# A change to a kernel

A Trainium2 kernel in Tile. Each change is traced through the code before it is run; then its result is given, and at the end why.

## The inputs

From the reference program:

~~~python
kernel_name = 'mk_gnn_ffn_d4_gnn_r8_5af5a5'
~~~

The reference program's inputs, by name, type and shape:

~~~text
x: float32 [1250, 512]
src: int32 [20000]
dst: int32 [20000]
edge_attr_4: float32 [20000, 4]
L0_gnn_W: float32 [512, 512]
L0_gnn_b: float32 [512]
L0_ffn_gate_w: float32 [8, 512]
L0_ffn_gate_b: float32 [8]
L0_ffn_w1: float32 [8, 512, 2048]
L0_ffn_b1: float32 [8, 2048]
L0_ffn_w2: float32 [8, 2048, 512]
L0_ffn_b2: float32 [8, 512]
L1_gnn_W: float32 [512, 512]
L1_gnn_W_edge: float32 [4, 512]
L1_gnn_att_src: float32 [4, 128]
L1_gnn_att_dst: float32 [4, 128]
L1_gnn_att_edge: float32 [4, 128]
L1_gnn_bias: float32 [512]
L1_gnn_gamma: float32 [512]
L1_gnn_beta: float32 [512]
L1_ffn_Wr: float32 [512, 8]
L1_ffn_br: float32 [8]
L1_ffn_W1: float32 [8, 512, 256]
L1_ffn_b1: float32 [8, 256]
L1_ffn_W2: float32 [8, 256, 512]
L1_ffn_b2: float32 [8, 512]
L2_gnn_W1: float32 [512, 1024]
L2_gnn_att_src1: float32 [4, 256]
L2_gnn_att_dst1: float32 [4, 256]
L2_gnn_b1: float32 [1024]
L2_gnn_W2: float32 [1024, 1024]
L2_gnn_att_src2: float32 [4, 256]
L2_gnn_att_dst2: float32 [4, 256]
L2_gnn_b2: float32 [1024]
L2_gnn_fcW: float32 [1024, 512]
L2_gnn_fcb: float32 [512]
L2_ffn_gfc1_w: float32 [512, 512]
L2_ffn_gfc1_b: float32 [512]
L2_ffn_gfc2_w: float32 [8, 512]
L2_ffn_gfc2_b: float32 [8]
L2_ffn_W1: float32 [256, 512]
L2_ffn_b1: float32 [256]
L2_ffn_W2: float32 [512, 256]
L2_ffn_b2: float32 [512]
L2_ffn_ln_g: float32 [512]
L2_ffn_ln_b: float32 [512]
L2_ffn_tv_W1: float32 [8, 256, 512]
L2_ffn_tv_b1: float32 [8, 256]
L2_ffn_tv_W2: float32 [8, 512, 256]
L2_ffn_tv_b2: float32 [8, 512]
L2_ffn_tv_ln_g: float32 [8, 512]
L2_ffn_tv_ln_b: float32 [8, 512]
L3_gnn_W_self: float32 [512, 512]
L3_gnn_W_neigh: float32 [512, 512]
L3_gnn_bias: float32 [512]
L3_gnn_gamma: float32 [512]
L3_gnn_beta: float32 [512]
L3_ffn_W_router: float32 [512, 32]
L3_ffn_b_router: float32 [32]
L3_ffn_W_up: float32 [8, 512, 1365]
L3_ffn_b_up: float32 [8, 1365]
L3_ffn_W_down: float32 [32, 1365, 512]
L3_ffn_b_down: float32 [32, 512]
~~~

## The kernel

This version passes the check below. Parts that the changes do not touch are left out, as marked.

~~~python
from contextlib import ExitStack
from types import SimpleNamespace
import concourse.bass as bass
import concourse.tile as tile
from concourse import mybir
from concourse._compat import with_exitstack
from concourse.masks import make_identity
F32 = mybir.dt.float32
F16 = mybir.dt.float16
BF16 = mybir.dt.bfloat16
I32 = mybir.dt.int32
U32 = mybir.dt.uint32
U16 = mybir.dt.uint16
AF = mybir.ActivationFunctionType
OP = mybir.AluOpType
AX = mybir.AxisListType
ds = bass.ds
N = 1250
E = 20000
D = 512
P = 125
NT = N // P
EJ = E // P
GS = 512
NG = 50
# ... lines 26 to 31 left out
class Net:
    def __init__(self, ctx, tc, a):
        self.ctx, self.tc, self.nc, self.a = ctx, tc, tc.nc, a
# ... lines 35 to 45 left out
        self.iota_p = c.tile([128, 1], F32, name="iota_p")
        nc.gpsimd.iota(self.iota_p, pattern=[[0, 1]], base=0, channel_multiplier=1,
                       allow_small_or_imprecise_dtypes=True)
        self.ones = c.tile([128, 128], F32, name="ones")
        nc.vector.memset(self.ones, 1.0)
        self.X = c.tile([P, NT, D], F32, name="X")
# ... lines 52 to 57 left out
    def pool(self, ctx, name, bufs=1, side=None):
        return ctx.enter_context(self.tc.tile_pool(name=name, bufs=bufs, side=side, reuse_waits="tile"))
# ... lines 60 to 64 left out
    def weights(self, src, p, n, name, queue=None):
# ... lines 66 to 73 left out
        self.nc.gpsimd.dma_start(t, bass.AP(tensor=src.tensor, offset=src.offset, ap=[[0, 128], [1, n]]))
# ... lines 75 to 84 left out
        s = pool.tile(shape, F32, name=name + "_s")
# ... lines 86 to 91 left out
    def layernorm(self, pool, out, x, name):
        nc = self.nc
        st = pool.tile([P, NT, 6], F32, name=name + "_st")
        mv = pool.tile([P, NT, 2], F32, name=name + "_mv")
# ... lines 96 to 105 left out
        for i in range(NT):
            if i % 2:
                nc.scalar.activation(out[:, i, :], x[:, i, :], AF.Identity,
                                     bias=nmr[:, i:i + 1], scale=r[:, i:i + 1])
# ... lines 110 to 120 left out
    def normed(self, ctx, name, transposed=True):
# ... lines 122 to 129 left out
    def l0_gnn(self, done):
        nc, tc, a, X, ES, SI = self.nc, self.tc, self.a, self.X, self.ES, self.SI
        W1 = N + 1
        with ExitStack() as ctx:
            p = self.pool(ctx, "g0")
            q = self.pool(ctx, "g0q", bufs=2)
            S = p.tile([P, NT, W1], U16, name="S")
# ... lines 137 to 139 left out
            with ExitStack() as c2:
# ... lines 141 to 157 left out
                st = r.tile([P, NT, 6], F32, name="g0_st")
                mv = r.tile([P, NT, 2], F32, name="g0_mv")
# ... lines 160 to 187 left out
                def stats(i):
                    nc.vector.bn_stats(st[:, i, :], X[:, i, :])
                    nc.vector.bn_aggr(mv[:, i, :], st[:, i, :])
                def scales():
                    v = r.tile([P, NT], F32, name="g0_v")
                    nc.vector.tensor_scalar(v, mv[:, :, 1], EPS, None, OP.add)
                    self.rsqrt(r, rs, v, "g0")
                    nc.vector.tensor_tensor(nmr, mv[:, :, 0], rs, OP.mult)
                    nc.vector.tensor_scalar(nmr, nmr, -1.0, None, OP.mult)
                def projected(i):
                    xn = q.tile([P, D], F32, name="g0xn")
# ... lines 199 to 230 left out
            with ExitStack() as c2:
                r = self.pool(c2, "g0r", bufs=2)
                one = self.pool(c2, "g0d")
# ... lines 234 to 299 left out
        ps = self.bank(name + "_ps")
# ... lines 301 to 343 left out
    def gather(self, out, table, idx):
        self.nc.gpsimd.indirect_dma_start(out=out, out_offset=None, in_=table,
                                          in_offset=bass.IndirectOffsetOnAxis(ap=idx, axis=0))
    def scatter_add(self, table, idx, rows):
        self.nc.gpsimd.indirect_dma_start(out=table, out_offset=bass.IndirectOffsetOnAxis(ap=idx, axis=0),
                                          in_=rows, in_offset=None, compute_op=OP.add)
    def l0_start(self, ctx):
        nc, tc, a, X, ne = self.nc, self.tc, self.a, self.X, 8
        f = self.f0 = SimpleNamespace()
        f.xnd = tc.dram_tile([N, D + ne], F32, name="f0xn")
        f.xd = tc.dram_tile([N + 192, D], F32, name="f0x")
        f.norm = Norm(self, ctx, "f0n", side="right")
# ... lines 356 to 367 left out
        def done(i):
            xn = f.norm.tile(i, X[:, i, :])
            nc.gpsimd.dma_start(f.xnd[i * P:(i + 1) * P, 0:D], xn)
            nc.gpsimd.dma_start(f.xd[i * P:(i + 1) * P, :], X[:, i, :])
            f.norm.lagged(i, later)
        return done
    def l0_ffn(self, route, nxt):
        nc, tc, a, X = self.nc, self.tc, self.a, self.X
# ... lines 376 to 378 left out
        xnd, xd = self.f0.xnd, self.f0.xd
        with ExitStack() as ctx:
# ... lines 381 to 426 left out
            prepare, done = self.l1_start(nxt)
# ... lines 428 to 444 left out
            def gathered(e):
                xgs[e] = []
                for r, (r0, rn) in enumerate(rows):
                    xg = q3.tile([128, D + ne], F32, name=f"f0xg{r}")
                    self.gather(xg[:rn, :], xnd, gi[:rn, e, r:r + 1])
                    xgs[e].append(xg)
            def turned(e):
                xgt[e] = q.tile([128, 4, cap], F32, name="f0xgt")
                for k in range(4):
                    ps = self.bank("f0_ps")
                    for r, (r0, rn) in enumerate(rows):
                        nc.tensor.transpose(ps[:, r0:r0 + rn], xgs[e][r][:rn, k * 128:(k + 1) * 128],
                                            self.ident[:rn, :rn])
                    self.copy(xgt[e][:, k, :], ps[:, :cap])
            def up(e, c):
# ... lines 460 to 462 left out
                for f in range(4):
# ... lines 464 to 468 left out
                    nc.scalar.activation(ht[e][:, ft, :], ps[:, :cap], AF.Gelu, bias=b1[:, e, ft:ft + 1])
# ... lines 470 to 477 left out
            def finish(e):
                yt = q.tile([128, 4, cap], F32, name="f0yt")
                for d in range(4):
                    nc.scalar.activation(yt[:, d, :], acc[e][d][:, :cap], AF.Identity, bias=b2[:, e, d:d + 1])
                if e == ne - 1:
                    nc.scalar.activation(self.g1.norm.nmr[0:1, 0:1], yt[0:1, 3, 0:1], AF.Sqrt,
                                         bias=self.g1.norm.eps[0:1, :], scale=0.0)
                for r, (r0, rn) in enumerate(rows):
# ... lines 486 to 496 left out
            def taken():
                o = q.tile([128, nf, cap], F32, name="f0ht").rearrange("p f c -> p (f c)")
                o = o[:, :2 * N].rearrange("p (r n) -> p r n", r=2)
                for r, (r0, rn) in enumerate(rows):
                    nc.vector.tensor_scalar(o[:rn, r, :], self.iota[:rn, :], R[:rn, ne - 1, r, 0:1],
                                            R[:rn, ne - 1, r, 1:2], OP.is_equal, OP.mult)
# ... lines 503 to 507 left out
            turned(0)
            for e in range(ne):
# ... lines 510 to 517 left out
                if e + 1 < ne:
                    turned(e + 1)
# ... lines 520 to 525 left out
            own = taken()
            finish(ne - 1)
            for t in range(NT):
                ps = self.bank("f0_ps5")
                for r, (r0, rn) in enumerate(rows):
                    nc.tensor.matmul(ps[:P, :], lhsT=own[:rn, r, t * P:(t + 1) * P], rhs=last[r][:rn, :],
                                     start=r == 0, stop=r == 1)
                nc.vector.tensor_tensor(X[:, t, :], X[:, t, :], ps[:P, :], OP.add)
                done(t)
    def l1_start(self, ctx):
        nc, tc, a, X, ES = self.nc, self.tc, self.a, self.X, self.ES
        nh, ch = 4, 128
        f = self.g1 = SimpleNamespace()
        f.t1 = tc.dram_tile([N, nh * (ch + 1) + nh], F32, name="t1")
        p = f.p = self.pool(ctx, "g1", side="right")
# ... lines 541 to 545 left out
        f.ctx = ExitStack()
# ... lines 547 to 551 left out
        f.norm = Norm(self, f.ctx, "g1n", side="right", bufs=2)
# ... lines 553 to 602 left out
        def done(i):
            f.norm.tile(i, X[:, i, :])
            nc.vector.tensor_tensor(X[:, i, :], X[:, i, :], f.bet[:P, :], OP.add)
            f.norm.lagged(i, later)
            if i == NT - 1:
                AD, M = f.AM[:, :, 0:nh], f.AM[:, :, nh:]
                nc.vector.tensor_tensor(M, f.AS, AD, OP.add)
                nc.vector.tensor_tensor(M, M, f.al[:P].to_broadcast([P, NT, nh]), OP.add)
                nc.vector.scalar_tensor_tensor(M, M, 0.2, M, OP.mult, OP.max)
        return prepare, done
    def l1_gnn(self, nxt):
        nc, a, X = self.nc, self.a, self.X
# ... lines 615 to 621 left out
        done = self.l1_route(nxt)
        with ExitStack() as c2:
            q = self.pool(c2, "g1f")
            q2 = self.pool(c2, "g1f2", bufs=2)
# ... lines 626 to 636 left out
            O = self.f1.norm.xn
# ... lines 638 to 648 left out
            for i in range(NT):
                nc.vector.tensor_tensor(O[:, i, :], O[:, i, :], mu[:P, :], OP.add)
                sq = q2.tile([P, D], F32, name="g1sq")
                nc.scalar.activation(sq, O[:, i, :], AF.Square)
                nc.tensor.matmul(ps, lhsT=self.ones[:P, :], rhs=sq, start=i == 0, stop=i == NT - 1)
            row = q.tile([1, D], F32, name="g1row")
            nc.vector.tensor_copy(row, ps[0:1, :])
            ps = self.bank("g1_ps6")
            for b in range(4):
                nc.tensor.matmul(ps[:, b:b + 1], lhsT=row[:, b * 128:(b + 1) * 128], rhs=self.ones[0:1, 0:1],
# ... lines 659 to 668 left out
            nc.tensor.matmul(ps, lhsT=self.ones, rhs=dg.rearrange("p b n -> p (b n)"), start=True, stop=True)
            for i in range(NT):
                nc.vector.tensor_tensor(O[:, i, :], O[:, i, :], ps[:P, :], OP.mult)
                nc.vector.tensor_tensor(X[:, i, :], X[:, i, :], O[:, i, :], OP.add)
                done(i)
    def l1_route(self, ctx):
# ... lines 675 to 681 stand in the diff
        f.br = self.rowbc(p, a["L1_ffn_br"], ne, "f1br")
        f.logits = {}
        def later(i, xt):
            if not f.logits:
                f.logits[0] = self.bank("f1_ps")
            for k in range(4):
                nc.tensor.matmul(f.logits[0][:P, i * ne:(i + 1) * ne], lhsT=xt[:, k, :],
                                 rhs=f.wr[:, k, :], start=k == 0, stop=k == 3)
        xts = {}
        def done(i):
# ... lines 692 to 698 stand in the diff
                    later(j, xts.pop(j))
            if i == NT - 1:
# ... lines 701 to 721 stand in the diff
            nc.vector.memset(fl, 1.0)
            nc.vector.memset(fl[:, :, 0:1], 0.0)
            lg = p.tile([P, NT, ne], F32, name="f1lg")
            nc.vector.tensor_tensor(lg, self.f1.logits[0][:P, :NT * ne].rearrange("p (t e) -> p t e", t=NT),
                                    self.f1.br[:P, None, :].to_broadcast([P, NT, ne]), OP.add)
            m8 = p.tile([P, NT, 8], F32, name="f1m8")
# ... lines 728 to 731 left out
            i1 = p.tile([P, NT], F32, name="f1i1")
            nc.vector.tensor_copy(i1, i8[:, :, 0])
            mk = p.tile([P, ne, NT], F32, name="f1mk")
            nc.vector.tensor_tensor(mk, i1[:, None, :].to_broadcast([P, ne, NT]),
                                    self.iota[:P, :ne, None].to_broadcast([P, ne, NT]), OP.is_equal)
# ... lines 737 to 748 left out
            ni = p.tile([P, ne], I32, name="f1ni")
            nc.vector.tensor_copy(ni, n1)
            gi = p.tile([P, ne], I32, name="f1gi")
# ... lines 752 to 756 left out
            more = p.tile([1, 1], I32, name="f1more")
            nc.vector.tensor_scalar(more, gend[0:1, ne - 1:], float(nm), -float(nm), OP.max, OP.add)
            eg = p.tile([1, ng, ne], F32, name="f1eg")
            nc.vector.tensor_tensor(eg, self.iota[0:1, :ng, None].to_broadcast([1, ng, ne]),
                                    gend[0:1, None, :].to_broadcast([1, ng, ne]), OP.is_ge)
            es = p.tile([1, ng], F32, name="f1es")
            nc.vector.tensor_reduce(es, eg, AX.X, OP.add)
            nc.vector.tensor_scalar(es, es, float(ne - 1), None, OP.min)
            ei = p.tile([1, ng], I32, name="f1ei")
# ... lines 766 to 775 left out
            posi = p.tile([P, NT], I32, name="f1posi")
            nc.vector.tensor_copy(posi, pos)
            qi = p.tile([P, 2, NT], I32, name="f1qi")
            nc.vector.tensor_scalar(qi[:, 0], posi, 127, None, OP.bitwise_and)
            nc.vector.tensor_scalar(qi[:, 1], posi, 7, None, OP.logical_shift_right)
# ... lines 781 to 783 left out
            nc.vector.tensor_tensor(sl, self.iota[:P, None, :128].to_broadcast([P, NT, 128]),
                                    qf[:, 0, :, None].to_broadcast([P, NT, 128]), OP.is_equal)
            gr = p.tile([P, NT, ng], F32, name="f1gr")
            nc.vector.tensor_tensor(gr, self.iota[:P, None, :ng].to_broadcast([P, NT, ng]),
                                    qf[:, 1, :, None].to_broadcast([P, NT, ng]), OP.is_equal)
            gn16 = p.tile([P, NT, ng], F16, name="f1gn16")
            nc.vector.tensor_tensor(gn16, gr, nid[:, :, None].to_broadcast([P, NT, ng]), OP.mult)
            ps = self.bank("f1_ps5")
            for t in range(NT):
                nc.tensor.matmul(ps[:, :ng], lhsT=sl[:, t, :], rhs=gn16[:, t, :], start=t == 0, stop=t == NT - 1)
            node = p.tile([128, ng], I32, name="f1node")
            nc.vector.tensor_copy(node, ps[:, :ng])
            xg, xt, w, b, h = {}, {}, {}, {}, {}
            def fetched(g, w4, wst):
                xg[g] = w4.tile([128, D], F32, name="f1xg")
                self.gather(xg[g], xnd, node[:, g:g + 1])
                r = nc.sync.value_load(ei[0:1, g:g + 1], min_val=0, max_val=ne - 1)
                w[g] = wst.tile([128, 2048], F32, name="f1w", tag="w")[:, :4 * hid + 2 * D]
                nc.sync.dma_start(w[g], a["L1_ffn_w"][ds(r, 1), :, :].rearrange("o p n -> (o p) n"))
                b[g] = w4.tile([128, D + 2], F32, name="f1b")
                nc.sync.dma_start(b[g], a["L1_ffn_b"][ds(r, 1), :, :].rearrange("o p n -> (o p) n"))
            def turned(g):
                ps = self.bank("f1_ps2")
                for k in range(4):
                    nc.tensor.transpose(ps[:, k * 128:(k + 1) * 128], xg[g][:, k * 128:(k + 1) * 128], self.ident)
                xt[g] = q.tile([128, 4, 128], F32, name="f1xt")
                self.copy(xt[g].rearrange("p k n -> p (k n)"), ps)
            def up(g):
# ... lines 812 to 818 left out
                for f in range(2):
                    nc.scalar.activation(h[g][:, f, :], ps[:, f * 128:(f + 1) * 128], AF.Relu,
                                         bias=b[g][:, D + f:D + f + 1])
            def down(g):
                w2 = w[g][:, 4 * hid:4 * hid + 2 * D].rearrange("p (k n) -> p k n", k=2)
                ps = self.bank("f1_ps4")
                for f in range(2):
# ... lines 826 to 832 stand in the diff
            flag = nc.values_load(more[0:1, 0:1], engines=[E.PE, E.DVE, E.Activation, E.Pool, E.SP], min_val=0,
                                  max_val=ng - nm)
            with tc.If(flag != 0), ExitStack() as c2:
                wr = self.pool(c2, "f1r")
                for g in range(nm, ng):
                    fetched(g, wr, wr)
                    turned(g)
                    up(g)
                    down(g)
            turned(0)
            for g in range(nm):
                if g + 2 < nm:
                    fetched(g + 2, w4, self.wst)
                up(g)
# ... lines 847 to 858 stand in the diff
            ps = self.bank(name + "_ps")
            for i in range(cn // P):
                self.nc.tensor.transpose(ps[:n, i * P:(i + 1) * P], src[:, c0 // P + i, :], self.ident[:P, :P])
            self.copy(row[:, c0:c0 + cn], ps[:n, :cn])
        self.nc.gpsimd.dma_start(dst, row)
    def gat(self, HT, H, kt, wa, W, bias, name):
# ... lines 865 to 867 left out
        asd = tc.dram_tile([2 * nh, N], F32, name=name + "_as")
        qd = tc.dram_tile([2 * nh, N], F32, name=name + "_qd")
        dd = tc.dram_tile([2 * nh, N], F32, name=name + "_dd")
        with ExitStack() as ctx:
            p = self.pool(ctx, name)
            bc = p.tile([128, 2 * nh], F32, name=name + "_b")
            nc.gpsimd.dma_start(bc, bias)
# ... lines 875 to 882 left out
            qm = self.pool(ctx, name + "m", bufs=3)
            qt = self.pool(ctx, name + "t", bufs=7)
# ... lines 885 to 887 left out
            for k in range(kt):
                for c, (c0, cn) in enumerate(thirds):
                    nc.tensor.matmul(pss[c][:2 * nh, :cn], lhsT=wa[:, k, :], rhs=HT[:, k, c0:c0 + cn],
                                     start=k == 0, stop=k == kt - 1)
            for c, (c0, cn) in enumerate(thirds):
# ... lines 893 to 925 left out
            def turned(h0):
                q = Q[:, :, h0:h0 + 2, :]
                qr = wide(4, "_qr")
                for c0, cn in CHUNKS:
                    ps = self.bank(name + "_ps5")
                    for i in range(cn // P):
                        nc.tensor.transpose(ps[:4, i * P:(i + 1) * P],
                                            q[:, c0 // P + i].rearrange("p h j -> p (h j)"), self.ident[:P, :P])
                    nc.scalar.copy(qr[:, c0:c0 + cn], ps[:4, :cn])
                nc.sync.dma_start(qd[2 * h0:2 * h0 + 4, :], qr)
            def projected(hf, i0, i1):
                for i in range(i0, i1):
                    ps = self.bank(name + "_ps6")
                    for k in range(kt):
                        nc.tensor.matmul(ps[:P, :], lhsT=HT[:, k, i * P:(i + 1) * P], rhs=ws[hf][k // 4][:, k % 4, :],
# ... lines 941 to 952 left out
            turned(0)
# ... lines 954 to 959 left out
            def exponents(h, s):
                e = es[h, s] = wide(P, "_e")
                nc.vector.scalar_tensor_tensor(e, qb[h][0], A8[:, s, h:h + 1], qb[h][1], OP.add, OP.max)
                nc.scalar.activation(e, e, AF.Exp, bias=A2[:, s, h:h + 1])
# ... lines 964 to 966 left out
            def aggregated(h, s):
# ... lines 968 to 970 left out
                for f in range(2):
                    if f == 1 and (h, s) == steps[-1]:
                        last_reciprocals()
                    for c, (c0, cn) in enumerate(thirds):
# ... lines 975 to 983 left out
            def evacuated(h):
                for f in range(2):
                    for c, (c0, cn) in enumerate(thirds):
                        nc.scalar.copy(HT[:, 2 * h + f, c0:c0 + cn], accs[h][f][c][:, :cn])
            rec = {}
            def rows_out(h):
                row = wide(1, "_row")
                for c, (c0, cn) in enumerate(thirds):
# ... lines 992 to 994 left out
                    nc.scalar.activation(row[:, c0:c0 + cn], ps[0:1, :cn], AF.Identity, bias=tiny[0:1, :])
                nc.sync.dma_start(dd[h:h + 1, :], row)
# ... lines 997 to 1004 left out
            def divided(h):
                o = HT[:, 2 * h:2 * h + 2, :]
                nc.vector.tensor_tensor(o, o, rec[h][:, None, :].to_broadcast([128, 2, N]), OP.mult)
                for f in range(2):
                    nc.scalar.activation(o[:, f], o[:, f], AF.Relu, bias=bc[:, 2 * h + f:2 * h + f + 1])
# ... lines 1010 to 1020 left out
            def last_divided():
                h = nh - 1
                r = wide(128, "_rec")
                for c, (c0, cn) in enumerate(thirds):
# ... lines 1025 to 1027 left out
                for c, (c0, cn) in enumerate(thirds):
                    for f in range(2):
                        o = HT[:, 2 * h + f, c0:c0 + cn]
                        nc.vector.tensor_tensor(o, accs[h][f][c][:, :cn], r[:, c0:c0 + cn], OP.mult)
                        nc.scalar.activation(o, o, AF.Relu, bias=bc[:, 2 * h + f:2 * h + f + 1])
# ... lines 1033 to 1036 left out
            for n, (h, s) in enumerate(steps):
                if late and n < 5:
                    maxima(2, range(2 * n, 2 * n + 2))
                if n == 5:
                    turned(2)
# ... lines 1042 to 1052 left out
                    divided(h - 1)
                if s == NT - 1 and h + 1 < nh:
                    evacuated(h)
            last_divided()
    def l2_norm(self, ctx):
        nc, a, X = self.nc, self.a, self.X
        f = self.g2 = SimpleNamespace()
# ... lines 1060 to 1071 stand in the diff
        with ctx:
            with ExitStack() as c2:
                q = self.pool(c2, "g2h")
                H = q.tile([P, NT, 4 * 256], F32, name="g2hh")
                for j, kt in ((1, 4), (2, 8)):
                    self.gat(HT, H, kt, self.wa[j - 1], a[f"L2_gnn_W{j}"], a[f"L2_gnn_b{j}"], f"g2{j}")
            self.l2_start(nxt)
            with ExitStack() as c2:
                q = self.pool(c2, "g2f", side="right")
# ... lines 1081 to 1085 left out
                for tiles in (range(0, 6), range(6, NT)):
                    pss = {}
                    for ks in (range(0, 6), range(6, 8)):
                        for i in tiles:
                            if i not in pss:
                                pss[i] = self.bank("g2_ps")
                            for k in ks:
                                nc.tensor.matmul(pss[i][:P, :], lhsT=HT[:, k, i * P:(i + 1) * P],
                                                 rhs=ws[k // 4][:, k % 4, :], start=k == 0, stop=k == 7)
                    for i in tiles:
                        nc.vector.tensor_tensor(X[:, i, :], X[:, i, :], pss[i][:P, :], OP.add)
                        self.f2.norm.stats(i, X[:, i, :])
                    self.f2.norm.scales(tiles[0], tiles[-1] + 1)
                    for i in tiles:
                        self.f2.norm.out(i, X[:, i, :], vector=i % 2 == 0)
    def l2_start(self, ctx):
        nc, a, ne = self.nc, self.a, 8
        f = self.f2 = SimpleNamespace()
        f.norm = Norm(self, ctx, "f2n", keep="both")
# ... lines 1105 to 1121 left out
        for r, nm in ((0, "b"), (32, "g")):
            base = self.rowbc(p, a["L2_ffn_ln_" + nm], D, "f2ln" + nm)
            nc.gpsimd.dma_start(tv[r:r + 8, :], a["L2_ffn_tv_ln_" + nm])
            f.ln[nm] = base, tv, r
    def merged_norm(self, nm):
        nc = self.nc
        base, tv, r = self.f2.ln[nm]
        tv = tv[r:r + 8, :]
        nc.vector.tensor_tensor(tv, tv, base[r:r + 8, :], OP.subtract)
        ps = self.bank("f2_ps0")
        nc.tensor.matmul(ps, lhsT=self.ones[r:r + 8, :], rhs=tv, start=True, stop=True)
        nc.vector.scalar_tensor_tensor(base, ps, 0.03, base, OP.mult, OP.add)
        return base
    def l2_ffn(self, start):
        nc, a, X, f2 = self.nc, self.a, self.X, self.f2
        ne, hid = 8, 256
        gb1, g2w, g2b, g2c, b1, tb1, tb2, p = f2.gb1, f2.g2w, f2.g2b, f2.g2c, f2.b1, f2.tb1, f2.tb2, f2.p
        XN, XNT = f2.norm.xn, f2.norm.xnt
        with ExitStack() as ctx:
            for i in range(NT):
                f2.norm.turned(i)
            w = self.weights(a["L2_ffn_gfc1_w"].rearrange("(k p) n -> p k n", p=128), 128, 2048, "f2gw")
            gs = p.tile([128, 4, len(CHUNKS)], F32, name="f2gs")
            for f in range(4):
                for c, (c0, cn) in enumerate(CHUNKS):
# ... lines 1147 to 1150 left out
                    nc.scalar.activation(ps[:, :cn], ps[:, :cn], AF.Relu, bias=gb1[:, f:f + 1],
# ... lines 1152 to 1172 left out
            t2 = self.pool(c2, "f2t", bufs=4, side="right")
            for nm, kt in (("W1", 4), ("W2", 2)):
                m[nm] = p.tile([128, 4 * hid], F32, name="f2m" + nm).rearrange("p (k n) -> p k n", k=kt)
                nc.sync.dma_start(m[nm], a["L2_ffn_" + nm].rearrange("(k p) n -> p k n", p=128))
                tv = a["L2_ffn_tv_" + nm].rearrange("e (k p) n -> e p k n", p=128)
                for e in range(0, ne, 2):
                    t = (self.wst if nm == "W1" else t2).tile([128, 2, kt, 4 * hid // kt], F32, name="f2tv", tag="w")
                    for j in range(2):
                        nc.sync.dma_start(t[:, j], tv[e + j])
                        tvs[nm, e + j] = t[:, j]
            def merged(nm, c0, c1):
                o = m[nm][:, :, c0:c1]
                for e in range(ne):
                    nc.vector.scalar_tensor_tensor(o, tvs[nm, e][:, :, c0:c1], g[:, e:e + 1], o, OP.mult, OP.add)
            h = p.tile([128, 2, N], F32, name="f2h")
            def up(f):
                for c0, cn in CHUNKS:
# ... lines 1190 to 1193 left out
                    nc.scalar.activation(h[:, f, c0:c0 + cn], ps[:, :cn], AF.Relu, bias=b1[:, f:f + 1])
# ... lines 1195 to 1208 left out
            done = start()
            nm = Norm(self, ctx, "f2l", bufs=2)
            for i in range(NT):
# ... lines 1212 to 1217 left out
                self.add_normed(nm, i, XN[:, i, :], lng)
                done(i)
    def add_normed(self, nm, i, h, gamma):
        nc, X = self.nc, self.X
        o = nm.tile(i, h, o=h)
        nc.vector.tensor_tensor(o, o, gamma[:P, :], OP.mult)
        nc.vector.tensor_tensor(X[:, i, :], X[:, i, :], o, OP.add)
    def l3_start(self, ctx):
        nc, a, X = self.nc, self.a, self.X
        f = self.g3 = SimpleNamespace()
        f.norm = Norm(self, ctx, "g3n", side="right")
        p = f.p = self.pool(ctx, "g3", side="right")
# ... lines 1230 to 1249 left out
        def done(i):
            f.norm.tile(i, X[:, i, :])
            nc.gpsimd.tensor_tensor(X[:, i, :], X[:, i, :], f.bet[:P, :], OP.add)
            f.norm.lagged(i, later)
        return done
    def l3_gnn(self, done):
        nc, X, f = self.nc, self.X, self.g3
        with ExitStack() as ctx:
            q = self.pool(ctx, "g3q", bufs=2)
            nm = Norm(self, ctx, "g3l", bufs=2)
            for i in range(NT):
# ... lines 1261 to 1267 left out
                self.add_normed(nm, i, h, f.gam)
                done(i)
    def l3_route(self, ctx, out):
        nc, tc, a, X, ne = self.nc, self.tc, self.a, self.X, 32
        f = self.f3 = SimpleNamespace()
        f.xnd = tc.dram_tile([N, D], F32, name="f3xn")
        f.norm = Norm(self, ctx, "f3n")
# ... lines 1275 to 1286 left out
        def done(i):
            xn = f.norm.tile(i, X[:, i, :])
            nc.gpsimd.dma_start(f.xnd[i * P:(i + 1) * P, :], xn)
            nc.gpsimd.dma_start(out[i * P:(i + 1) * P, :], X[:, i, :])
            f.norm.lagged(i, later)
        return done
    def l3_ffn(self, out, route):
        nc, tc, a, X = self.nc, self.tc, self.a, self.X
# ... lines 1295 to 1298 left out
        xnd = self.f3.xnd
        with ExitStack() as ctx:
# ... lines 1301 to 1309 left out
            ng = ne // gs
# ... lines 1311 to 1325 left out
            def up(g, c):
# ... lines 1327 to 1333 left out
                for f in range(f0, min(f0 + 4, nf)):
# ... lines 1335 to 1339 left out
                    nc.scalar.activation(ht[g][:fr[f], f, :], ps[:fr[f], :gs * k], AF.Silu,
                                         bias=bu[:fr[f], g, f:f + 1])
# ... lines 1342 to 1426 left out
    def l1_edges(self, ctx):
# ... lines 1428 to 1440 left out
        st, pr = {}, {}
        def gathers(g, after=False):
# ... lines 1443 to 1472 left out
                pr[i]["R"] = q.tile([nr + 3 * nh, 2 * GS], BF16, name="R")
            nc.scalar.copy(pr[i]["R"][:, j0 * GS:j1 * GS], pc[:nr + 3 * nh, j0 * GS:j1 * GS])
        def turned(g):
            for k in range(4):
                nc.tensor.transpose(tr[:P, k * 128:(k + 1) * 128], st[g]["oh"][:, k, :], self.ident)
            ohT = st[g]["ohT"] = q4.tile([P, GS], F32, name="ohT")
            nc.scalar.copy(ohT, tr[:P, :])
        def spread(g):
            for h in range(nh):
                nc.tensor.matmul(mx[h][:P, :], lhsT=SEL[:, h, :], rhs=pr[g // 2]["R"][:, g % 2 * GS:(g % 2 + 1) * GS],
                                 start=True, stop=True)
# ... lines 1484 to 1514 left out
        def parts(g):
# ... lines 1516 to 1532 left out
        def added(g):
            b, co = st.pop(g)["b"], pr[g // 2]["co"][:, g % 2, :]
            for h in range(nh):
                dst = ACC[:, ds(b, 1), h, :]
                c0 = (h % 2) * (ch + 1)
                nc.vector.scalar_tensor_tensor(dst, dst, co[:, h:h + 1], ac[h // 2][:P, None, c0:c0 + ch + 1],
                                               OP.mult, OP.add)
# ... lines 1540 to 1543 left out
        def one(f, i, j, *args):
# ... lines 1545 to 1566 left out
        with self.tc.manual_schedule(engines={E.DVE, E.Activation, E.PE}):
# ... lines 1568 to 1635 left out
    def l2_scores(self, p):
        nc, a = self.nc, self.a
        n = 0
        for c, kt in enumerate((4, 8)):
# ... lines 1640 to 1660 left out
    def slots(self, p, wm, cap, name, between):
# ... lines 1662 to 1664 left out
        with ExitStack() as c2:
            q = self.pool(c2, name + "s")
            pi = q.tile([128, 1], I32, name=name + "_pi")
            nc.vector.tensor_copy(pi, self.iota_p)
            j = q.tile([128, 1], I32, name=name + "_j")
            nc.vector.tensor_scalar(j, pi, nj - 1, None, OP.bitwise_and)
            ei = q.tile([128, 1], I32, name=name + "_ei")
# ... lines 1672 to 1675 left out
            nc.vector.tensor_scalar(lo, ef, float(nj), None, OP.mult)
# ... lines 1677 to 1679 left out
            nc.vector.tensor_scalar(same, dif, float(nj), None, OP.is_lt)
            nc.vector.scalar_tensor_tensor(same, dif, 0.0, same, OP.is_ge, OP.mult)
            base = q.tile([128, 1], I32, name=name + "_base")
# ... lines 1683 to 1693 left out
            T = q.tile([128, 1], I32, name=name + "_t")
            cnt = q.tile([128, 1], F32, name=name + "_cnt")
            ge = q.tile([128, 1], F32, name=name + "_ge")
            top = q.tile([128, 1], I32, name=name + "_top")
            for sh in (26, 22, 18, 14, 10, 6, 2, 0):
# ... lines 1699 to 1702 left out
                nc.vector.tensor_scalar(ge, cnt, float(cap), 1.0 if sh else 0.25, OP.is_ge, OP.mult)
# ... lines 1704 to 1711 left out
            nc.vector.tensor_scalar(n1, n1, -1.0, float(cap), OP.mult, OP.add)
# ... lines 1713 to 1715 left out
            nc.vector.tensor_scalar(eq, V, t, None, OP.is_equal)
            sc = q.tile([128, N], F32, name=name + "_sc")
            one = self.ones[:, 0:1].to_broadcast([128, N])
            nc.vector.tensor_tensor_scan(sc, one, eq, 0.0, OP.mult, OP.add)
            nc.vector.scalar_tensor_tensor(eq, sc, n1, eq, OP.is_le, OP.mult)
            nc.vector.scalar_tensor_tensor(m, V, t, eq, OP.is_gt, OP.add)
            nc.vector.tensor_tensor_scan(sc, one, m, 0.0, OP.mult, OP.add)
# ... lines 1723 to 1730 left out
    def grouped(self, ctx):
        nc, tc, a = self.nc, self.tc, self.a
        EP, EQ = 80, E // 80
        table = tc.dram_tile([E + GS, REC], F32, name="table")
        p = self.pool(ctx, "ord")
        di = p.tile([EP, EQ + 1], I32, name="di")
        si = p.tile([EP, EQ], I32, name="si")
# ... lines 1738 to 1760 left out
        for b in range(1, NT):
            nc.vector.tensor_scalar(ge, df[:, :EQ], float(P * b), None, OP.is_ge, OP.add, accum_out=cn[:, b - 1:b])
        ps = self.bank("ord_ps")
        nc.tensor.matmul(ps[:, :NT], lhsT=self.ones[:EP, :], rhs=cn, start=True, stop=True)
        wrong = p.tile([1, 1], I32, name="wrong")
        nc.vector.tensor_copy(wrong, ps[0:1, NT - 1:NT])
        G = p.tile([128, NT + 1], F32, name="G")
        nc.vector.memset(G[:, 0:1], float(E))
# ... lines 1769 to 1772 left out
        ngi = p.tile([128, NT], I32, name="ngi")
        nc.vector.tensor_scalar(ngi, cnt, float(GS - 1), float(GS), OP.add, OP.max)
        nc.vector.tensor_scalar(ngi, ngi, 9, None, OP.logical_shift_right)
        ng = p.tile([128, NT], F32, name="ng")
        nc.vector.tensor_copy(ng, ngi)
        start = p.tile([128, NT], F32, name="start")
        nc.vector.tensor_tensor_scan(start, self.ones[:, :NT], ng, 0.0, OP.mult, OP.add)
        nc.vector.tensor_tensor(start, start, ng, OP.subtract)
        nc.vector.tensor_tensor(self.more, start[0:1, NT - 1:], ng[0:1, NT - 1:], OP.add)
        nc.vector.tensor_scalar(self.more, self.more, NM, -NM, OP.max, OP.add)
        off = p.tile([128, NT], F32, name="off")
        nc.vector.tensor_scalar(off, G[:, :NT], -1.0, float(E), OP.mult, OP.add)
        w = p.tile([128, NT], F32, name="w")
        nc.vector.scalar_tensor_tensor(w, start, -float(GS), off, OP.mult, OP.add)
# ... lines 1787 to 1795 left out
        row = p.tile([128, NG], F32, name="row")
        nc.vector.tensor_reduce(row, m, AX.X, OP.add)
        nc.vector.scalar_tensor_tensor(row, self.iota[:, :NG], float(GS), row, OP.mult, OP.add)
        rowi = p.tile([1, NG], I32, name="rowi")
        nc.vector.tensor_scalar(rowi, row[0:1, :], float(E), None, OP.min)
# ... lines 1801 to 1805 left out
        nc.vector.tensor_scalar(first, gb, -1.0, float(P), OP.add, OP.mult)
        ET = mybir.EngineType
        self.flag = nc.values_load(self.more[0:1, 0:1], engines=[ET.PE, ET.DVE, ET.Activation, ET.Pool], min_val=0,
                                   max_val=NG - NM)
        flag = nc.values_load(wrong[0:1, 0:1], engines=[ET.Pool, ET.DVE, ET.PE], min_val=0, max_val=E)
        with tc.If(flag != 0):
            with ExitStack() as c2:
                q = self.pool(c2, "rank")
                lt = q.tile([128, 128], F32, name="lt")
                nc.vector.tensor_scalar(lt, self.iota[:, :128], self.iota_p, None, OP.is_gt)
                one = q.tile([EP, EQ], F32, name="one")
                nc.vector.memset(one, 1.0)
# ... lines 1818 to 1820 left out
                for b in range(NT):
                    nc.vector.tensor_scalar(oh, df[:, :EQ], float(P * b), None, OP.is_ge)
                    nc.vector.scalar_tensor_tensor(oh, df[:, :EQ], float(P * (b + 1)), oh, OP.is_lt, OP.mult)
                    nc.vector.tensor_tensor_scan(sc[:, b, :], one, oh, 0.0, OP.mult, OP.add)
# ... lines 1825 to 1827 left out
                add = q.tile([EP, NT], F32, name="add")
# ... lines 1829 to 1832 left out
                for b in range(NT):
                    nc.vector.tensor_scalar(oh, df[:, :EQ], float(P * b), None, OP.is_ge)
                    nc.vector.scalar_tensor_tensor(oh, df[:, :EQ], float(P * (b + 1)), oh, OP.is_lt, OP.mult)
                    nc.vector.scalar_tensor_tensor(oh, sc[:, b, :], add[:, b:b + 1], oh, OP.add, OP.mult)
                    nc.vector.tensor_tensor(pos, pos, oh, OP.add)
                posi = q.tile([EP, EQ], I32, name="posi")
                nc.vector.tensor_copy(posi, pos)
                for j in range(EQ):
                    st = nc.gpsimd.indirect_dma_start(
                        out=table, out_offset=bass.IndirectOffsetOnAxis(ap=posi[:, j:j + 1], axis=0),
                        in_=rec[:, j, :], in_offset=None)
                    tc.declare_no_dep(st.ins, group="rec", reason="every edge has its own row")
                    tc.add_to_no_dep_group("rec", st.ins)
        return table, rowi
class Norm:
    def __init__(self, net, ctx, name, side=None, keep=False, bufs=3, scalar=False):
        self.n, self.name = net, name
        p = net.pool(ctx, name, side=side)
        self.q = net.pool(ctx, name + "q", bufs=bufs, side=side)
        self.xn = p.tile([P, NT, D], F32, name=name + "_xn") if keep else None
        self.xnt = p.tile([128, 4, N], F32, name=name + "_xnt") if keep == "both" else None
        self.mv = p.tile([P, NT, 2], F32, name=name + "_mv")
        self.r = p.tile([P, NT], F32, name=name + "_r")
        self.nmr = p.tile([P, NT], F32, name=name + "_nmr")
        self.eps = p.tile([P, 1], F32, name=name + "_eps")
        net.nc.vector.memset(self.eps, EPS)
        self.outs, self.turns, self.scalar = {}, {}, scalar
    def stats(self, i, x):
        nc = self.n.nc
# ... lines 1862 to 1872 stand in the diff
        nc.vector.tensor_scalar(s, s, -0.5, 1.5, OP.mult, OP.add)
        nc.vector.tensor_tensor(r, r, s, OP.mult)
        nc.vector.scalar_tensor_tensor(self.nmr[:, i0:i1], self.mv[:, i0:i1, 0], -1.0, r, OP.mult, OP.mult)
    def out(self, i, x, vector=False, o=None):
        nc = self.n.nc
        if o is not None:
            pass
        elif self.xn is not None:
            o = self.xn[:, i, :]
        else:
            o = self.q.tile([P, D], F32, name=self.name + "_o")
        if vector:
            nc.vector.tensor_scalar(o, x, self.mv[:, i, 0:1], self.r[:, i:i + 1], OP.subtract, OP.mult)
        else:
            nc.scalar.activation(o, x, AF.Identity, bias=self.nmr[:, i:i + 1], scale=self.r[:, i:i + 1])
        self.outs[i] = o
        return o
    def tile(self, i, x, vector=False, o=None):
        self.stats(i, x)
        self.scales(i, i + 1)
        return self.out(i, x, vector, o)
    def pair(self, i, x):
        self.stats(i, x[:, i, :])
        if i % 2:
            self.scales(i - 1, i + 1)
            for j in (i - 1, i):
                self.out(j, x[:, j, :])
        return i % 2
    def lagged(self, i, later):
        if i > 0:
            self.turns[i - 1] = self.turned(i - 1)
        if i > 1:
            later(i - 2, self.turns.pop(i - 2))
        if i == NT - 1:
            self.turns[i] = self.turned(i)
            for j in (i - 1, i):
                later(j, self.turns.pop(j))
    def turned(self, i, t=None):
        o, nc = self.outs.pop(i), self.n.nc
        ps = self.n.bank(self.name + "_ps")
        for k in range(4):
            nc.tensor.transpose(ps[:, k * P:(k + 1) * P], o[:, k * 128:(k + 1) * 128], self.n.ident[:P, :P])
        if t is not None:
            pass
        elif self.xnt is not None:
            t = self.xnt[:, :, i * P:(i + 1) * P]
        else:
            t = self.q.tile([128, 4, P], F32, name=self.name + "_t")
        (nc.scalar.copy if self.scalar else self.n.copy)(t, ps[:, :4 * P].rearrange("p (k n) -> p k n", k=4))
        return t
@with_exitstack
def tile_gnn(ctx: ExitStack, tc: tile.TileContext, a, out: bass.AP):
    n = Net(ctx, tc, a)
    f1, g2, f2, g3 = ExitStack(), ExitStack(), ExitStack(), ExitStack()
# ... lines 1927 to 1932 left out
    n.l1_ffn(n.l2_norm(g2))
    f1.close()
    n.l2_gnn(g2, f2)
# ... lines 1936 to 1941 left out
def _layout_l3(i):
# ... lines 1943 to 1946 left out
    i["L3_ffn_W_up"] = np.concatenate([v[..., c:c + 512].reshape(g, 128, -1) for c in range(0, ff, 512)], axis=2)
# ... lines 1948 to 1951 left out
    i["L3_ffn_W_down_last"] = np.concatenate(
        [wd[:, full:], i.pop("L3_ffn_b_down")[:, None, :], np.zeros((e, 95 - ff % 128, d), wd.dtype)], axis=1)
def _layout_l1(i):
# ... lines 1955 to 1957 left out
    i["L1_gnn_att"] = np.stack([i.pop(f"L1_gnn_att_{t}").T for t in ("src", "dst", "edge")], axis=-1)
    i["L1_gnn_W_edge"] = i["L1_gnn_W_edge"].reshape(4, 4, 128).transpose(2, 1, 0)
    i["L1_gnn_gamma"] = i["L1_gnn_gamma"].reshape(4, 128).T
def _layout_l1f(i):
# ... lines 1962 to 1964 left out
    i["L1_ffn_w"] = np.concatenate([
        w1.reshape(e, 4, 128, h).transpose(0, 2, 1, 3).reshape(e, 128, -1),
        w2.reshape(e, 2, 128, d).transpose(0, 2, 1, 3).reshape(e, 128, -1)], axis=2)
    i["L1_ffn_b"] = np.concatenate([np.broadcast_to(b2[:, None, :], (e, 128, d)), b1.transpose(1, 0, 2)], axis=2)
def _layout_l2(i):
    import numpy as np
    for j in (1, 2):
# ... lines 1972 to 1977 left out
        i[f"L2_gnn_att{j}"] = np.stack(att, axis=-1)
# ... lines 1979 to 2027 left out
~~~

## The check

Each version is built for the chip and then run in the instruction-level simulator with its race detector on. The run must end, and the outputs must be finite and agree with the reference within bounds. A version can fail by a data race, a semaphore race, a deadlock, NaN or inf, wrong values, a read of memory that it has not written, or a refusal by the build. The simulator fills memory that was never written with NaN and refuses most reads of bytes that still belong to an earlier tile. Tile gives a tile its slot at its first write; tiles of one tag take their slots in the order in which the code first writes them, while other ready work may be reordered; a deadlock over slots is found when the kernel is built.

## Change 1, to the kernel above

~~~diff
--- before.py
+++ after.py
@@ -675,7 +675,7 @@
         nc, a, X, ne = self.nc, self.a, self.X, 8
         f = self.f1 = SimpleNamespace()
         p = f.p = self.pool(ctx, "f1")
-        f.xnd = self.tc.dram_tile([N, D], F32, name="f1xn")
+        f.xnd = self.tc.dram_tile([N + 1, D], F32, name="f1xn")
         f.norm = Norm(self, ctx, "f1n", keep="rows", scalar=True)
         f.wr = p.tile([128, 4, ne], F32, name="f1wr")
         nc.gpsimd.dma_start(f.wr, a["L1_ffn_Wr"].rearrange("(k p) e -> p k e", p=128))
@@ -692,7 +692,7 @@
             if not f.norm.pair(i, X):
                 return
             for j in (i - 1, i):
-                nc.gpsimd.dma_start(f.xnd[j * P:(j + 1) * P, :], f.norm.xn[:, j, :])
+                nc.gpsimd.dma_start(f.xnd[1 + j * P:1 + (j + 1) * P, :], f.norm.xn[:, j, :])
                 xts[j] = f.norm.turned(j)
             for j in (i - 3, i - 2):
                 if j >= 0:
@@ -701,21 +701,20 @@
                 for j in (i - 1, i):
                     later(j, xts.pop(j))
         return done
-    def l1_ffn(self, done):
+    def l1_ffn(self, norm):
         nc, tc, a, X = self.nc, self.tc, self.a, self.X
         ne, hid, ng, nm = 8, 256, 17, 13
-        ys = tc.dram_tile([ng * 128, D], F32, name="f1ys")
+        yd = tc.dram_tile([N + 1, D], F32, name="f1yd")
         with ExitStack() as ctx:
             p, xnd = self.f1.p, self.f1.xnd
             q = self.pool(ctx, "f1q", bufs=2)
             w4 = self.pool(ctx, "f1w", bufs=4)
-            z = p.tile([128, D], F32, name="f1z")
+            z = p.tile([1, D], F32, name="f1z")
             nc.vector.memset(z, 0.0)
-            for g in range(nm, ng):
-                nc.gpsimd.dma_start(ys[g * 128:(g + 1) * 128, :], z)
+            nc.gpsimd.dma_start(xnd[0:1, :], z)
             nid = p.tile([P, NT], F32, name="f1nid")
             for t in range(NT):
-                nc.vector.tensor_scalar(nid[:, t:t + 1], self.iota_p[:P, :], float(t * P), None, OP.add)
+                nc.vector.tensor_scalar(nid[:, t:t + 1], self.iota_p[:P, :], float(1 + t * P), None, OP.add)
             lt = p.tile([128, 128], F32, name="f1lt")
             nc.vector.tensor_scalar(lt, self.iota[:, :128], self.iota_p, None, OP.is_gt)
             fl = p.tile([P, ne, NT], F32, name="f1fl")
@@ -826,7 +825,10 @@
                     nc.tensor.matmul(ps, lhsT=h[g][:, f, :], rhs=w2[:, f, :], start=f == 0, stop=f == 1)
                 y = q.tile([128, D], F32, name="f1y")
                 nc.vector.tensor_tensor(y, ps, b[g][:, :D], OP.add)
-                nc.scalar.dma_start(ys[g * 128:(g + 1) * 128, :], y)
+                st = nc.gpsimd.indirect_dma_start(
+                    out=yd, out_offset=bass.IndirectOffsetOnAxis(ap=node[:, g:g + 1], axis=0), in_=y, in_offset=None)
+                tc.declare_no_dep(st.ins, group="f1yd", reason="every node has its own row; row 0 isn't read")
+                tc.add_to_no_dep_group("f1yd", st.ins)
             for g in range(2):
                 fetched(g, w4, self.wst)
             E = mybir.EngineType
@@ -847,12 +849,33 @@
                 if g + 1 < nm:
                     turned(g + 1)
                 down(g)
-            q2 = self.pool(ctx, "f1o", bufs=4)
+            q2 = self.pool(ctx, "f1o", bufs=8)
+            o = {}
             for i in range(NT):
-                o = q2.tile([P, D], F32, name="f1og")
-                self.gather(o, ys, posi[:, i:i + 1])
-                nc.vector.tensor_tensor(X[:, i, :], X[:, i, :], o, OP.add)
-                done(i)
+                o[i] = q2.tile([P, D], F32, name="f1og")
+                nc.sync.dma_start(o[i], yd[1 + i * P:1 + (i + 1) * P, :])
+            parts = [(0, 1), (1, 2)] + [(i, i + 2) for i in range(2, NT, 2)]
+            def added(i):
+                nc.vector.tensor_tensor(X[:, i, :], X[:, i, :], o[i], OP.add)
+            def begun(i0, i1):
+                for i in range(i0, i1):
+                    if i > i0:
+                        added(i)
+                    norm.stats(i, X[:, i, :])
+                return norm.roots(i0, i1)
+            with tc.manual_schedule(engines={mybir.EngineType.DVE}):
+                added(0)
+                s = begun(0, 1)
+                for n, (i0, i1) in enumerate(parts):
+                    if i1 < NT:
+                        added(i1)
+                    norm.scales(i0, i1, s)
+                    for i in range(i0, i1):
+                        norm.out(i, X[:, i, :])
+                    for i in range(i0, i1):
+                        norm.turned(i, self.g2.HT[:, 0:4, i * P:(i + 1) * P])
+                    if i1 < NT:
+                        s = begun(*parts[n + 1])
     def row_to_dram(self, pool, dst, src, n, name):
         row = pool.tile([8, N], F32, name=name, tag="row")[:n, :]
         for c0, cn in CHUNKS:
@@ -1060,12 +1083,7 @@
         p = self.pool(ctx, "g2", side="right")
         f.HT = p.tile([128, 8, N], F32, name="g2ht")
         f.ctx = ExitStack()
-        nm = Norm(self, f.ctx, "g2n", side="right", scalar=True)
-        def done(i):
-            if nm.pair(i, X):
-                for j in (i - 1, i):
-                    nm.turned(j, f.HT[:, 0:4, j * P:(j + 1) * P])
-        return done
+        return Norm(self, f.ctx, "g2n", side="right", scalar=True)
     def l2_gnn(self, ctx, nxt):
         nc, a, X, HT = self.nc, self.a, self.X, self.g2.HT
         self.g2.ctx.close()
@@ -1862,11 +1880,15 @@
         st = self.q.tile([P, 6], F32, name=self.name + "_st")
         nc.vector.bn_stats(st, x)
         nc.vector.bn_aggr(self.mv[:, i, :], st)
-    def scales(self, i0, i1):
-        nc, m = self.n.nc, i1 - i0
+    def roots(self, i0, i1):
+        s = self.q.tile([P, NT], F32, name=self.name + "_s")[:, :i1 - i0]
+        self.n.nc.scalar.activation(s, self.mv[:, i0:i1, 1], AF.Sqrt, bias=self.eps)
+        return s
+    def scales(self, i0, i1, s=None):
+        nc = self.n.nc
         r, v = self.r[:, i0:i1], self.mv[:, i0:i1, 1]
-        s = self.q.tile([P, NT], F32, name=self.name + "_s")[:, :m]
-        nc.scalar.activation(s, v, AF.Sqrt, bias=self.eps)
+        if s is None:
+            s = self.roots(i0, i1)
         nc.vector.reciprocal(r, s)
         nc.vector.scalar_tensor_tensor(s, v, EPS, r, OP.add, OP.mult)
         nc.vector.tensor_tensor(s, s, r, OP.mult)
~~~

### Trace

1. The hunks in order.
   - `f.xnd` grows from N to N+1 rows (DRAM).
   - `done(i)` in `l1_route` writes rows `1 + j * P` to `1 + (j + 1) * P`.
   - `l1_ffn` takes `norm`. `ys` becomes `yd` of [1251, 512]. `z` shrinks to one row and is sent to `xnd[0:1]`. `nid` gains 1.
   - `down` replaces the ACT-queue store by a Pool-queue indirect scatter keyed by `node[:, g]`, in a no-dependency group.
   - The tail pool `f1o` goes from 4 to 8 buffers. Gathers become plain SP loads from `yd`, followed by a DVE-ordered loop of `added`, `stats`, `roots`, `scales`, `out` and `turned`.
   - `l2_norm` returns the `Norm` itself.
   - `Norm.scales` is split, with `roots` doing the Sqrt.

2. Rows of `xnd`. For j=0 the store covers 1..125, for j=4 it covers 501..625, and for j=9 it covers 1126..1250. Row 0 comes from `nc.gpsimd.dma_start(xnd[0:1, :], z)`, after a `memset` of `z` on the same [1,512] shape. All 1251 rows have a writer before the first `fetched`, whose gather takes `xnd` whole, so Tile's tracking puts it behind those writes. No unwritten row is reachable.

3. Values of `nid`. With t=0, p=0 the value is 1; with t=4 the range is 501..625; with t=9, p=124 it is 1+1125+124 = 1250. Is that exact in `gn16`, which is F16? Integers up to 2048 are exact in fp16, so yes. The product `sl.T @ gn16` sums over tokens, and each slot is held by at most one token, so `node` holds either the token's number plus one or 0 for an empty slot. `node` is I32 copied from PSUM, with maximum 1250 against 1251 rows. Both gather and scatter stay in bounds, and an empty slot gathers zeros, which are finite.

4. Does every row of `yd` that is read get written? Reads are `yd[1 + i * P:1 + (i + 1) * P, :]`: 1..125 for i=0 and 1126..1250 for i=9. Each token has one position `pos`, hence one slot. Slots of groups 0..12 are scattered unconditionally; groups 13..16 are scattered under `flag != 0`, with `more` measuring the last `gend` above `nm`. When the branch is skipped no token sits there. So rows 1..1250 each get one write, and row 0 of `yd` is never loaded. The removed zero-fill of `ys` groups 13..16 served gathers from a table by position and has no reader now.

5. Order of scatters against loads. Does the no-dependency group drop the wait of the loads? `declare_no_dep(st.ins, group="f1yd", ...)` and `add_to_no_dep_group` name only the scatter instructions. The SP loads are outside the group, so their read-after-write edges on `yd` remain. The edges on `y` (the DVE add into it) and on `node` are with non-members as well and stay. `f1y` has 2 buffers, so the add of g=2 waits for the scatter of g=0; the scatter's source is not overwritten early.

6. Row 0 of `yd`: 13×128 = 1664 slots for 1250 tokens leave at least 414 slots unused if all tokens fit there, so several scatters write row 0, and one scatter may name it many times. The Trainium skill's DMA page warns that a repeated destination index in one DMA lands only one writer's data, and that separate DMAs are not ordered by their queue. Scatters g=0 and g=1 can therefore overlap on row 0. Is this a fault? The contents are never read, and every real row is unique, so no value depends on it. Whether the detector reports a declared group on actual bytes is not printed; the declaration names exactly this overlap. This stays the riskiest access, with no consequence for the data.

7. Same-engine placement: the scatter is on Pool, which is legal for indirect DMA, with `y` in SBUF. Inside the `If`, Pool is among the engines of `values_load`, and the gathers already use it there. On Pool the gather of g+2 precedes the scatter of g; it needs a free `f1xg` slot out of four, released by `turned` of an earlier group, which does not need that scatter. No circle forms.

8. Tail slots. `o` takes eight buffers for ten tiles: loads 0..7 fill them, load 8 waits for the reader of `o[0]`, which is `added(0)`, and load 9 for `added(1)`. DVE's fixed order begins with `added(0)`, and `added(8)` comes much later. No DVE instruction ahead of `added(1)` needs load 8, so the order runs through.

9. The DVE loop by hand. `parts` is (0,1),(1,2),(2,4),(4,6),(6,8),(8,10).
   - Start: add 0, stats 0, root 0.
   - n=0: add 1, scales 0, out 0, turn 0, then stats 1 and root.
   - n=1: add 2, scales 1, out 1, turn 1, then stats 2, add 3, stats 3, root.
   - n=3, (4,6): add 6, scales, outs 4 and 5, turns, then stats 6, add 7, stats 7.
   - n=5, (8,10): `i1 < NT` is false, so only scales, outs and turns.
   
   Every X tile is added once before its `bn_stats`, and every tile is normalised once.

10. `Norm` slots: `_s` has three buffers, one root live at a time across `scales`. `_o` has three, with at most two outputs written before both `turned` calls read them: outs 2 and 3, then turns 2 and 3. The `turned` copy is on ACT since `scalar=True`, so the DVE list holds no PSUM copy. For DVE to wait on ACT's `roots`, ACT needs `mv`, written earlier on DVE. ACT's `out` needs `r` and `nmr` from `scales`, also earlier. The order is acyclic.

11. Names: the dropped `m` was used only for `s`; the printed remainder of `scales` uses `r`, `s` and `self.nmr[:, i0:i1]`. Other callers pass two arguments and take `s=None`. `self.g2.HT` exists because `n.l2_norm(g2)` is evaluated before `l1_ffn` starts. Its context closes only in `l2_gnn`, after the last `out`.

12. Space: `f1o` adds 4×2 KiB = 8 KiB per partition. The total cannot be formed, since many pools are in lines left out; `z` keeps its per-partition reservation of 2 KiB.

13. Weighing. Indices, coverage, slots and DVE order all close. What remains is row 0 of `yd`, written by several scatters, neighbours such as g=0 and g=1 unordered, covered by the group declaration and by loads beginning at row 1; behind it stands the 8 KiB of unknown space. A pass is the likelier forecast, with a reported race on row 0 the first alternative.

Verdict before the run: it passes the check (chance of passing: 73 in 100).

### Result

The version failed with a data race.

~~~text
RaceCondition: Single-core race (core 0)
WRITE(f1yd_11958) without proper synchronization with prior op WRITE(f1yd_11958) that updates DMASW0_49 to 1120, but this WRITE only waited on DMASW0_49 >= 1104. Both are SDMA packets (numbered per (queue, engine) ring, over the whole run, in the order their producers registered them): prior is packets on SWDGE queue 0 (qPoolDynamic) engines 13,14,15 (#278 on engine 0); current is packets on SWDGE queue 0 (qPoolDynamic) engines 13,14,15 (#280 on engine 0): the two DMAs spray these bytes over their engines differently (or the simulator does not know which engine moves which byte of one of them, [cut]
Prior Instruction I-12351 :  PL DMACopy wait:S[DVE_49]>=2222 out=[dt.float32@f1yd_11958_set:[[512, 1251], [1, 512]]] in=[dt.float32@f1y_12347_set:[[512, 128], [1, 512]], dt.int32@f1node_12070_set:[[17, 128], [1, 1]], R[Pool_last_index_12349]] queue=qPoolDynamic mode=Copy oob_is_err=True cce_op=AluOpType.bypass single_packet=False ant_dge_precooked=False  update:S[DMASW0_49]+=16
Current Instruction I-12395 :  PL DMACopy wait:S[DVE_49]>=2224 out=[dt.float32@f1yd_11958_set:[[512, 1251], [1, 512]]] in=[dt.float32@f1y_12391_set:[[512, 128], [1, 512]], dt.int32@f1node_12070_set+1:[[17, 128], [1, 1]], R[Pool_last_index_12393]] queue=qPoolDynamic mode=Copy oob_is_err=True cce_op=AluOpType.bypass single_packet=False ant_dge_precooked=False  update:S[DMASW2_49]+=16
Current Inst
~~~

## Trying a fix

Step 6 found this overlap and wrongly called it harmless. Prior I-12351 scatters by `f1node` column 0, current I-12395 by column 1; the latter waits on DMASW0_49 for 1104, not 1120. The message is cut. Give every empty slot its own destination row, even within one scatter.

~~~diff
--- before.py
+++ after.py
@@ -705,5 +705,5 @@
         nc, tc, a, X = self.nc, self.tc, self.a, self.X
         ne, hid, ng, nm = 8, 256, 17, 13
-        yd = tc.dram_tile([N + 1, D], F32, name="f1yd")
+        yd = tc.dram_tile([N + 1 + ng * 128, D], F32, name="f1yd")
         with ExitStack() as ctx:
             p, xnd = self.f1.p, self.f1.xnd
@@ -793,4 +793,11 @@
             node = p.tile([128, ng], I32, name="f1node")
             nc.vector.tensor_copy(node, ps[:, :ng])
+            spare = p.tile([128, ng], F32, name="f1spare")
+            nc.vector.scalar_tensor_tensor(spare, self.iota[:, :ng], 128.0,
+                                           self.iota_p[:, 0:1].to_broadcast([128, ng]), OP.mult, OP.add)
+            nc.vector.tensor_scalar(spare, spare, float(N + 1), None, OP.add)
+            nc.vector.scalar_tensor_tensor(spare, ps[:, :ng], 0.0, spare, OP.is_equal, OP.mult)
+            dest = p.tile([128, ng], I32, name="f1dest")
+            nc.vector.tensor_tensor(dest, ps[:, :ng], spare, OP.add)
             xg, xt, w, b, h = {}, {}, {}, {}, {}
             def fetched(g, w4, wst):
@@ -827,6 +834,6 @@
                 nc.vector.tensor_tensor(y, ps, b[g][:, :D], OP.add)
                 st = nc.gpsimd.indirect_dma_start(
-                    out=yd, out_offset=bass.IndirectOffsetOnAxis(ap=node[:, g:g + 1], axis=0), in_=y, in_offset=None)
-                tc.declare_no_dep(st.ins, group="f1yd", reason="every node has its own row; row 0 isn't read")
+                    out=yd, out_offset=bass.IndirectOffsetOnAxis(ap=dest[:, g:g + 1], axis=0), in_=y, in_offset=None)
+                tc.declare_no_dep(st.ins, group="f1yd", reason="every slot, used or empty, has its own row")
                 tc.add_to_no_dep_group("f1yd", st.ins)
             for g in range(2):
~~~

Used slots keep rows 1 to 1250. Empty ones get 1251 + 128g + p, from 1251 to 3426 in a table of 3427 rows, so no two scatter writes meet and the group's claim is true. Gathers still use `node`, and the loads still read rows 1 to 1250. Two small tiles take little space. The remaining risk is the tail, the loads and the fixed DVE order, which the run had likely not reached. Chance of passing: 85 in 100.

The patched version passed the check.

The run confirms that with a row for each slot the check passes, the tail's loads and DVE order included; it was not run on a chip. The patch cures the fault for the check and keeps neighbouring scatters unordered, at the price of 17·128 = 2176 more rows in `yd`. "wrongly called it harmless" holds for the check alone. That one scatter's empty slots also need separate rows was not tested: the message sets two DMAs against each other. The printed part of the message names no row. That the shared row is row 0 follows from the code and from the patch, which moves only the empty slots' writes. That each token has a slot of its own rests on lines left out, where `pos` is computed; the passing run agrees with it.

## Why change 1 failed

The rule is the stated check's: a data race fails a version, and no exemption for bytes that are never read is printed. A declared group removes Tile's edges between its members, so two members need disjoint indices unless something else orders them. Before the change the `ys` stores were disjoint by position, `g * 128` to `(g + 1) * 128`, empty slots included. On a chip row 0 is never loaded, so the outputs would not suffer (not run).

On a chip. Only the checker objects to this; by the code and the pages no harm to the result on a chip follows (not run).

The trace in hindsight. Step 6 went wrong for the check. It found the overlap, "several scatters write row 0", and closed it because "The contents are never read" and "the declaration names exactly this overlap". That treats a dependency declaration as an excuse to the race detector, after admitting that this was not printed. Its judgement that no value depends on the row still stands.

The `reason` strings were a hint: the `rec` group claims "every edge has its own row", which is disjointness, whereas `f1yd` added "row 0 isn't read", which concedes an overlap. Step 13 then ranked the race only as the first alternative to a pass.

The step's count holds: 1664 − 1250 = 414 unused slots. Steps 3 and 4 hold for the real nodes, whose rows 1 to 1250 the patched version keeps. The 8 KiB that steps 12 and 13 held open is in the patched version too, and it was built and passed.

To carry over. When indirect scatters are put in a no-dependency group, check that any two that nothing else orders have disjoint index sets, including the rows used for empty slots. A dump row shared by two such scatters is a write-write race to this checker even if nothing reads it.
